# A change to a kernel

A Trainium2 kernel in Tile for eight cores. Each change is traced through the code before it is run; then its result is given, and at the end why.

## The inputs

From the reference program:

~~~python
kernel_name = 'mk_perceiver_d1_seqx_r4_dbbf55'
~~~

The reference program's inputs, by name, type and shape, before any split over the cores:

~~~text
x: bfloat16 [32, 64, 256]
ctx_1024: bfloat16 [32, 1601, 256]
L0_xattn_Wq: bfloat16 [256, 256]
L0_xattn_bq: bfloat16 [256]
L0_xattn_Wk: bfloat16 [256, 256]
L0_xattn_bk: bfloat16 [256]
L0_xattn_Wv: bfloat16 [256, 256]
L0_xattn_bv: bfloat16 [256]
L0_xattn_gamma: bfloat16 [256]
L0_xattn_beta: bfloat16 [256]
L0_attn_w_kv: bfloat16 [256, 512]
L0_attn_w_q: bfloat16 [128, 256]
L0_attn_b_q: bfloat16 [128]
L0_attn_w_out: bfloat16 [256, 256]
L0_attn_b_out: bfloat16 [256]
L0_ffn_router_w: bfloat16 [16, 256]
L0_ffn_router_bias: bfloat16 [16]
L0_ffn_up_proj: bfloat16 [16, 256, 128]
L0_ffn_gate_proj: bfloat16 [16, 256, 128]
L0_ffn_down_proj: bfloat16 [16, 128, 256]
L0_ffn_sh_gate: bfloat16 [256, 256]
L0_ffn_sh_up: bfloat16 [256, 256]
L0_ffn_sh_down: bfloat16 [256, 256]
~~~

## The kernel

This version passes the check below. Parts that the changes do not touch are left out, as marked.

~~~python
from concourse import mybir
F32 = mybir.dt.float32
BF = mybir.dt.bfloat16
HF = mybir.dt.float16
AF = mybir.ActivationFunctionType
ALU = mybir.AluOpType
AX = mybir.AxisListType
EPS = 1e-5
NK = 1601
# ... lines 10 to 15 stand in the diff
    return {"x": (every, None, None), "ctx_1024": (every, None, None)}
def kernel(tc, ins, outs):
    nc = tc.nc
    out = outs[0]
    groups = [list(range(8))]
    with (
        tc.sbuf_pool(name="const", bufs=1) as cp,
        tc.sbuf_pool(name="work", bufs=2) as wp,
    ):
        x1r = [cp.tile([128, 256], F32, name=f"x1r{t}") for t in range(2)]
        evt = cp.tile([32, 8, 8, 256], BF, name="evt")
        ev = [evt[t * 16:t * 16 + 16] for t in range(2)]
        with tc.collective(
            replica_groups=groups,
            shared_outs=[x1r[0][:], x1r[1][:], evt[:]],
            sems=5,
        ) as cc:
            with tc.manual_schedule(engines=MANUAL):
                body(tc, nc, ins, out, cp, wp, x1r, ev, cc)
def body(tc, nc, ins, out, cp, wp, x1r, ev, cc):
    x, ctx = ins["x"], ins["ctx_1024"]
    def rows2(ap):
        return ap.rearrange("(h p) f -> p h f", p=128)
    def load(name, shape, view, eng=None):
        t = cp.tile(shape, BF, name="w_" + name)
        (eng or nc.sync).dma_start(out=t[:], in_=view)
# ... lines 42 to 51 stand in the diff
    bq = load("bq", [128, 2], ins["L0_xattn_bq"].rearrange("(h p) -> p h", p=128), nc.scalar)
    nc.scalar.preload_act_table_set("natural_log_exp_and_others")
    C = {}
    CT = cp.tile([TAIL, 4, 256], BF, name="CT")
    def load_ctx(b, k):
        C[b, k] = cp.tile([128, 4, 256], BF, name=f"C{b}_{k}")
        v = ctx[b, 0:1536, :].rearrange("(p t) d -> p t d", t=12)
        nc.sync.dma_start(out=C[b, k][:], in_=v[:, k * 4:k * 4 + 4, :])
    def key_tile(b, i):
        return C[b, i // 4][:, i % 4] if i < 12 else CT[:, b]
    for k in range(3):
        load_ctx(0, k)
        load_ctx(2, k)
    nc.sync.dma_start(out=CT[:], in_=ctx[:, 1536:NK, :].rearrange("b k d -> k b d"))
    for k in range(3):
        load_ctx(1, k)
        load_ctx(3, k)
    wv = load("v", [128, 2, 256], rows2(ins["L0_xattn_Wv"]))
    bv = bcast("v", ins["L0_xattn_bv"], 256)
    gam = bcast("gam", ins["L0_xattn_gamma"], 256)
# ... lines 72 to 78 stand in the diff
    rw = load("rw", [16, 256], ins["L0_ffn_router_w"][:, :])
    rb = bcast("rb", ins["L0_ffn_router_bias"], 16)
    shg = load("shg", [128, 2, 256], rows2(ins["L0_ffn_sh_gate"]))
    shu = load("shu", [128, 2, 256], rows2(ins["L0_ffn_sh_up"]))
    shd = load("shd", [128, 2, 256], rows2(ins["L0_ffn_sh_down"]))
    gate, up, down = [], [], []
    gv = ins["L0_ffn_gate_proj"].rearrange("k (p i) e -> p k i e", i=2)
    uv = ins["L0_ffn_up_proj"].rearrange("k (p i) e -> p k i e", i=2)
    dv_ = ins["L0_ffn_down_proj"].rearrange("k e d -> e k d")
    for q in range(2):
        s = slice(q * 8, q * 8 + 8)
        gate.append(load(f"gate{q}", [128, 8, 2, 128], gv[:, s]))
        up.append(load(f"up{q}", [128, 8, 2, 128], uv[:, s]))
        down.append(load(f"down{q}", [128, 8, 256], dv_[:, s]))
    eps = cp.tile([128, 1], F32, name="eps")
    nc.vector.memset(eps[:], EPS)
    mhalf = cp.tile([128, 1], F32, name="mhalf")
    nc.vector.memset(mhalf[:], -0.5)
    zz = cp.tile([128, 512], BF, name="zz")
    nc.vector.memset(zz[:], 0.0)
    idf = cp.tile([128, 128], F32, name="idf")
    idb = cp.tile([128, 128], BF, name="idb")
    nc.gpsimd.memset(idf[:], 1.0)
    nc.gpsimd.affine_select(
        out=idf[:], in_=idf[:], compare_op=ALU.is_equal, fill=0.0, base=0,
        pattern=[[-1, 128]], channel_multiplier=1,
    )
    nc.vector.tensor_copy(idb[:], idf[:])
    idh = cp.tile([128, 128], HF, name="idh")
    nc.vector.tensor_copy(idh[:], idf[:])
# ... lines 109 to 124 left out
    sel = cp.tile([128, 16, 128], BF, name="sel")
    cbT = cp.tile([128, 128], BF, name="cbT")
    cbT1 = cp.tile([16, 128], BF, name="cbT1")
    cB = cp.tile([128, 16, 128], BF, name="cB")
    cB_dram = tc.dram_tile([16, 128], BF, name="cB_dram")
    at = [cp.tile([128, 16, 32], HF, name=f"at{a}") for a in range(2)]
    Vm = cp.tile([128, 8, 4, 4, 16], HF, name="Vm")
    Wr = [cp.tile([128, 8, 32], BF, name=f"wr{t}") for t in range(2)]
# ... lines 133 to 139 left out
    def flat(ap):
        return ap.rearrange("p a b -> p (a b)")
    class Norm:
        def __init__(self, src, pool_pow=False):
            self.st = wp.tile([128, 6], F32, name="st")
            self.mv = wp.tile([128, 2], F32, name="mv")
            self.rs = wp.tile([128, 1], F32, name="rs", bufs=4)
            self.src, self.pool_pow = src, pool_pow
        def stats(self):
            self.moments()
            self.rstd()
        def moments(self):
            nc.vector.bn_stats(out=self.st[:], in_=self.src)
            nc.vector.bn_aggr(out=self.mv[:], in_=self.st[:])
        def rstd(self):
            if self.pool_pow:
                nc.vector.tensor_scalar(
                    out=self.rs[:], in0=self.mv[:, 1:2], scalar1=EPS, scalar2=None, op0=ALU.add
                )
                nc.gpsimd.tensor_tensor(out=self.rs[:], in0=self.rs[:], in1=mhalf[:], op=ALU.pow)
            else:
                nc.scalar.activation(self.rs[:], self.mv[:, 1:2], AF.Ln, bias=eps[:])
                nc.scalar.activation(self.rs[:], self.rs[:], AF.Exp, scale=-0.5)
        def high(self, hi, eng=None):
            (eng or nc.vector).tensor_scalar(
                out=hi, in0=self.src, scalar1=self.mv[:, 0:1], scalar2=self.rs[:],
                op0=ALU.subtract, op1=ALU.mult,
            )
    with (
# ... lines 169 to 175 stand in the diff
        def ftile():
            return pm.tile([128, 512], F32, name="mm")
        def warm(n, p):
            for _ in range(n):
                nc.tensor.matmul(p[:], lhsT=zz[:, 0:128], rhs=zz[:], start=True, stop=True)
        def copy(eng, dst, src):
# ... lines 182 to 386 stand in the diff
            out=mask4[:].unsqueeze(2), in0=m16v[:, :, 0:1], in1=m16v[:, :, 1:2], op=ALU.add
        )
        woP = cp.tile([128, 2, 256], BF, name="woP")
        for o in range(2):
            nc.gpsimd.tensor_copy(
                woP[:, o, :].rearrange("p (h v) -> p h v", h=16),
# ... lines 393 to 399 stand in the diff
        )
        wx = cp.tile([P17, 2, 8, 16], BF, name="wx")
        for t in range(2):
            nc.gpsimd.tensor_copy(wx[:, t], wkv[:, t:32:2].unsqueeze(1).to_broadcast([P17, 8, 16]))
        wqT = cp.tile([128, 2, 128], BF, name="wqT")
        wqTp = cp.tile([128, 2, 128], BF, name="wqTp")
        rT = cp.tile([128, 2, 16], BF, name="rT")
        def prep_q():
            p = btile()
            for h in range(2):
                nc.tensor.transpose(p[:, h * 128:h * 128 + 128], w_q[:, h * 128:h * 128 + 128], idb[:])
                nc.tensor.transpose(
                    p[:, 256 + h * 16:256 + h * 16 + 16], rw[:, h:256:2], idb[0:16, 0:16]
                )
            nc.scalar.copy(flat(wqT[:]), p[:, 0:256])
            nc.scalar.copy(flat(rT[:]), p[:, 256:288])
            nc.gpsimd.tensor_copy(
                wqTp[:].rearrange("p h (a e) -> p h a e", a=16),
# ... lines 418 to 423 stand in the diff
                nc.tensor.matmul(
# ... lines 425 to 436 stand in the diff
            for c in range(2):
                for r_ in range(2):
                    o = c * 256 + r_ * 128
                    cols = src[:, r_, c:256:2] if interleaved else src[:, r_, c * 128:c * 128 + 128]
# ... lines 441 to 482 stand in the diff
        x1h = [cp.tile([128, 256], BF, name=f"x1h{t}") for t in range(2)]
        x1l = [cp.tile([128, 256], BF, name=f"x1l{t}") for t in range(2)]
        qs = [cp.tile([128, 8, 2, 16], F32, name="qs")]
        def X_T(t, eng):
            p = htile()
            for h in range(2):
                nc.tensor.transpose(p[:, h * 128:h * 128 + 128], Xh[t][:, h * 128:h * 128 + 128], idh[:])
            copy(eng, flat(XT[t][:]), p[:, 0:256])
        def q_proj(t):
            for h in range(2):
                nc.tensor.matmul(
                    (pq, pq1)[t][:, 0:128], lhsT=wqT[:, h, :], rhs=XT[t][:, h, :],
                    start=(h == 0), stop=(h == 1),
                )
        def q_out(t):
            nc.scalar.activation(
                qs[0][:, :, t, :], (pq, pq1)[t][:, 0:128].rearrange("p (j m) -> p j m", j=8),
                AF.Identity, bias=bq4[:], scale=0.25,
            )
        def u_proj(t):
            for h in range(2):
                nc.tensor.matmul(
# ... lines 505 to 528 stand in the diff
        pu = ps2.tile([128, 2, 256], F32, name="pu")
        pq = ps2.tile([128, 512], F32, name="pq")
# ... lines 531 to 547 stand in the diff
        u_proj(0)
        n2[1].moments()
        n2[1].rstd()
        for t in range(2):
            nc.tensor.matmul(pk[:, 0:136], lhsT=bqp[:], rhs=flat(Wb[t][:]), start=(t == 0), stop=False)
        X_T(0, "A")
        n2[1].high(Xh[1][:])
        for t in range(2):
            nc.gpsimd.tensor_tensor(out=x1b[t][:], in0=x1r[t][:], in1=bout[:], op=ALU.add)
            nc.gpsimd.tensor_copy(x1h[t][:], x1b[t][:])
            nc.gpsimd.tensor_tensor(out=x1l[t][:], in0=x1b[t][:], in1=x1h[t][:], op=ALU.subtract)
        u_proj(1)
        U = cp.tile([128, 2, 136], HF, name="U")
        nc.vector.tensor_copy(U[:], pu[:, :, 0:136])
        X_T(1, "A")
        q_proj(0)
        q_out(0)
        for h in range(2):
            nc.tensor.matmul(pk[:, 0:136], lhsT=wqTp[:, h, :], rhs=U[:, h, :], start=False, stop=(h == 1))
        q_proj(1)
        pv = ftile()
        for b in range(8):
            for t in range(2):
                for j in range(4):
                    nc.tensor.matmul(
# ... lines 573 to 576 left out
        Km = [cp.tile([128, 4, 4, P17], F32, name=f"Km{a}") for a in range(2)]
        pkv = pk[:, 0:136].rearrange("p (b k) -> p b k", b=8)
        q_out(1)
        for a in range(2):
            nc.vector.tensor_tensor(
                out=Km[a][:], in0=pkv[:, a * 4:a * 4 + 4].unsqueeze(2).to_broadcast([128, 4, 4, P17]),
                in1=mask4[:].unsqueeze(1).unsqueeze(3).to_broadcast([128, 4, 4, P17]), op=ALU.mult,
            )
        def v_out(j):
            copy(
                "A", Vm[j * 32:j * 32 + 32, :, :, j, :],
# ... lines 588 to 592 left out
        ps3_cm = tc.psum_pool(name="ps3", bufs=1)
# ... lines 594 to 596 left out
        for b in range(8):
            for g in range(4):
                r0 = 32 * (b % 4)
                c0 = g * 512 + (b // 4) * 68
                nc.tensor.matmul(
                    s4[r0:r0 + 32, c0:c0 + 68],
# ... lines 603 to 606 left out
        pw_ = ftile()
        warm(9, pw_)
        e = [wp.tile([128, 16, P17], F32, name="e") for a in range(2)]
        for a in range(2):
            sv = s4v[:, :, a * 68:a * 68 + 68].rearrange("p g (h k) -> p g h k", k=P17)
            mx = wp.tile([128, 16], F32, name="mx")
            nc.vector.tensor_reduce(
                out=mx[:].rearrange("p (g h) -> p g h", g=4), in_=sv, axis=AX.X, op=ALU.max
            )
            nc.vector.tensor_tensor(
                out=e[a][:].rearrange("p (g h) k -> p g h k", g=4), in0=sv,
                in1=mx[:].rearrange("p (g h) -> p g h", g=4).unsqueeze(3).to_broadcast([128, 4, 4, P17]),
                op=ALU.subtract,
            )
            nc.scalar.activation(e[a][:], e[a][:], AF.Exp)
# ... lines 622 to 624 left out
        aT = [cp.tile([128, 4, 128], HF, name=f"aT{a}") for a in range(2)]
        with (
            tc.psum_pool(name="psg", bufs=3) as pg_,
            tc.psum_pool(name="pso", bufs=1) as po_,
        ):
            oT = [cp.tile([128, 2, 8, 16], HF, name=f"oT{h}") for h in range(2)]
            po = [pg_.tile([128, 512], F32, name="gu") for h in range(2)]
            def probs(a):
                sm = wp.tile([128, 16], F32, name="sm")
                nc.vector.tensor_reduce(out=sm[:], in_=e[a][:], axis=AX.X, op=ALU.add)
                nc.vector.reciprocal(sm[:], sm[:])
                nc.vector.tensor_tensor(
                    out=at[a][:, :, 0:P17], in0=e[a][:],
                    in1=sm[:].unsqueeze(2).to_broadcast([128, 16, P17]), op=ALU.mult,
                )
                p = htile()
                for g in range(4):
                    nc.tensor.transpose(
                        p[:, g * 128:g * 128 + 128], flat(at[a][:, g * 4:g * 4 + 4, :]), idh[:]
                    )
                return p
            def heads(a, p, eng):
                copy(eng, flat(aT[a][:]), p[:, 0:512])
                for b in range(4):
                    for g in range(4):
                        r0 = 64 * (g % 2)
                        nc.tensor.matmul(
                            po[g // 2][r0:r0 + 64, a * 128 + b * 32:a * 128 + b * 32 + 32],
                            lhsT=flat(Vm[:, a * 4 + b, g]),
# ... lines 654 to 656 left out
            X3 = [cp.tile([128, 2, 128], HF, name=f"X3{t}") for t in range(2)]
            X3T = [cp.tile([128, 2, 128], HF, name=f"X3T{t}") for t in range(2)]
            cb = [cp.tile([128, 16], BF, name=f"cb{t}") for t in range(2)]
            py, n3, pt3, rt = [None] * 2, [None] * 2, [None] * 2, [dict() for _ in range(2)]
            def residual_in(t):
                py[t] = ftile()
                for n, src in enumerate((x1h, x1l)):
                    nc.tensor.matmul(
                        py[t][:, 0:256], lhsT=idb[:], rhs=src[t][:], start=(n == 0), stop=False
# ... lines 666 to 675 left out
            heads(0, pa0, "A")
            residual_in(1)
            heads(1, pa1, "D")
            for h in range(2):
                copy(
                    "DA"[h], oT[h][:], po[h][:, 0:256].rearrange("p (j t m) -> p t j m", j=8, t=2),
                )
            def norm3a(t):
                n3[t] = Norm(py[t][:, 0:256], pool_pow=True)
                n3[t].stats()
            def norm3b(t):
                nc.vector.tensor_scalar(
                    out=X3[t][:].rearrange("p i d -> p d i"),
                    in0=py[t][:, 0:256].rearrange("p (d i) -> p d i", i=2),
                    scalar1=n3[t].mv[:, 0:1], scalar2=n3[t].rs[:], op0=ALU.subtract, op1=ALU.mult,
                )
            def X3_T(t):
                pt3[t] = htile()
                for i in range(2):
                    nc.tensor.transpose(pt3[t][:, i * 128:i * 128 + 128], X3[t][:, i, :], idh[:])
            def X3_hi(t):
                nc.scalar.copy(flat(X3T[t][:]), pt3[t][:, 0:256])
            def route_mm(t):
                rt[t]["pl"] = pl = btile()[:].bitcast(F32)
                nc.tensor.matmul(pl[:, 0:16], lhsT=sel[:, 0, :], rhs=rb[:], start=True, stop=False)
# ... lines 701 to 704 left out
            def route_a(t):
                lg = rt[t]["pl"][:, 0:16]
                rt[t]["m8"] = m8 = wp.tile([128, 8], F32, name="m8")
                rt[t]["nb"] = nb = wp.tile([128, 1], F32, name="nb")
                nc.vector.max(m8[:], lg)
                nc.vector.tensor_scalar(
                    out=nb[:], in0=m8[:, 0:1], scalar1=m8[:, 1:2], scalar2=-0.5,
                    op0=ALU.add, op1=ALU.mult,
                )
            def route_b(t):
                lg = rt[t]["pl"][:, 0:16]
                rt[t]["th"] = th = wp.tile([128, 16], F32, name="thr")
                nc.scalar.activation(th[:], lg, AF.Tanh, bias=rt[t]["nb"][:])
            def route_c(t):
                lg = rt[t]["pl"][:, 0:16]
                top = wp.tile([128, 16], F32, name="top")
                nc.vector.tensor_scalar(
                    out=top[:], in0=lg, scalar1=rt[t]["m8"][:, 1:2], scalar2=0.5,
                    op0=ALU.is_ge, op1=ALU.mult,
                )
                nc.vector.scalar_tensor_tensor(
                    out=cb[t][:], in0=rt[t]["th"][:], scalar=1.0, in1=top[:], op0=ALU.add, op1=ALU.mult
                )
            def comb_T(t):
                pb = btile()
                nc.tensor.transpose(pb[0:16, 0:128], cb[t][:], idb[:])
                if t == 0:
                    nc.vector.tensor_copy(cbT[0:16, :], pb[0:16, 0:128])
                else:
                    nc.vector.tensor_copy(cbT1[:], pb[0:16, 0:128])
                    nc.sync.dma_start(out=cB_dram[:], in_=cbT1[:])
                    nc.sync.dma_start(
                        out=flat(cB[:]), in_=cB_dram[:].flatten().partition_broadcast(128)
                    )
            dst = out.rearrange("(m t) (s j) d -> t m s j d", t=2, j=8)
            accs = [po_.tile([128, 512], F32, name="acc"), None]
# ... lines 741 to 743 left out
            def gate_up(i):
# ... lines 745 to 747 left out
                for u in range(2):
                    k = kp * 2 + u
                    e_ = k - 2
                    for w in range(2):
                        for c in range(2):
                            if kp == 0:
                                lhs = (shgT, shuT)[w][:, c, k * 128:k * 128 + 128]
# ... lines 755 to 761 left out
            def silu(i):
                ths[i] = th = wp.tile([128, 256], BF, name="th", bufs=3)
                nc.scalar.activation(th[:], pgs[i][:, 0:256], AF.Silu)
            def gated(i):
                hus[i] = hu = wp.tile([128, 256], BF, name="hu", bufs=6)
                nc.vector.tensor_tensor(out=hu[:], in0=ths[i][:], in1=pgs[i][:, 256:512], op=ALU.mult)
# ... lines 768 to 771 left out
            def weigh(i):
# ... lines 773 to 776 left out
                hcs[i] = hc = wp.tile([128, 256], BF, name="hc", bufs=4)
                if t == 1:
                    nc.vector.tensor_tensor(
                        out=hc[:], in0=hus[i][:], in1=flat(cB[:, kp * 2 - 2:kp * 2, :]), op=ALU.mult
                    )
                    return
                pc = ftile()
                for u in range(2):
                    nc.tensor.matmul(
                        pc[:, u * 128:u * 128 + 128], lhsT=sel[:, kp * 2 + u - 2, :],
                        rhs=cbT[:], start=True, stop=True,
                    )
                nc.vector.tensor_tensor(out=hc[:], in0=hus[i][:], in1=pc[:, 0:256], op=ALU.mult)
            def down_proj(i):
                t, kp = step(i)
                first, last = i % 9 == 0, i % 9 == 8
                if first and t == 1:
                    accs[1] = ftile()
                for u in range(2):
                    k = kp * 2 + u
                    rhs = shdT[:, k, :] if kp == 0 else down[(k - 2) // 8][:, (k - 2) % 8, :]
                    nc.tensor.matmul(
                        accs[t][:, 0:256], lhsT=hcs[i][:, u * 128:u * 128 + 128], rhs=rhs,
                        start=(first and u == 0), stop=(last and u == 1),
                    )
                if not last:
                    return
                for p0, n, sem in ((0, 128, 2),) if t == 0 else ((0, 64, 3), (64, 64, 4)):
                    rows, js = slice(p0, p0 + n), slice(p0 // 16, (p0 + n) // 16)
                    y = wp.tile([128, 256], BF, name=f"y{p0}")
                    nc.vector.tensor_tensor(
                        out=y[rows], in0=accs[t][rows, 0:256], in1=x2[t][rows], op=ALU.add
                    )
                    land = ev[t][:, :, js, :]
                    inc = cc.remote_dma_broadcast_einops(
                        land, y[rows], remote_sem=cc.sems[sem], repeat="R (j m) d -> S m R j d",
                        sizes={"m": 16},
                    )
                    cc.wait_inc(cc.sems[sem], inc, acquire=[land])
                    (nc.scalar if p0 else nc.sync).dma_start(out=dst[t][:, :, js, :], in_=land)
# ... lines 817 to 819 left out
            warm(4, accs[0])
# ... lines 821 to 829 left out
            nc.scalar.copy(x2[0][:], py[0][:, 0:256])
# ... lines 831 to 875 left out
~~~

## The check

Each version is built for the chip and then run in the instruction-level simulator with its race detector on. The run must end, and the outputs must be finite and agree with the reference within bounds. A version can fail by a data race, a semaphore race, a deadlock, NaN or inf, wrong values, a read of memory that it has not written, or a refusal by the build. The simulator fills memory that was never written with NaN and refuses most reads of bytes that still belong to an earlier tile. Tile gives a tile its slot at its first write; tiles of one tag take their slots in the order in which the code first writes them, while other ready work may be reordered; a deadlock over slots is found when the kernel is built.

## Change 1, to the kernel above

~~~diff
--- before.py
+++ after.py
@@ -10,6 +10,16 @@
 NT = 13
 TAIL = NK - 12 * 128
 P17 = 17
+STAGE1 = """
+wkT:P T00:P xh0:D xh1:D wkTe:A xT0:P E00:D T20:P xe0:A E20:D xT1:P T01:P xe1:A T21:P
+E01:D q0:P E21:D q1:P qe0:A T02:P qe1:D T22:P E02:D p0:P p1:P pe0:A T03:P T10:P pe1:A
+E03:D E22:A S01:P E10:D S00:P M01:D S02:P M00:D T30:P M02:D S03:P T31:P E30:A M03:D
+T11:P N0:D E31:D X01:A T32:P E11:D X00:A T12:P E32:D S11:P X02:A E12:D S10:P X03:A S12:P
+M10:D T13:P PT00:P E13:D PT02:P M12:D PE00:A S13:P PT01:P M11:D C00:P X12:A M13:D N1:D
+PE01:D X10:A PT12:P PE02:D C01:P PE12:D X11:A C02:P sm0:D d1:D X13:A PT10:P ch0:A PT11:P
+al:A pr0:P PE10:A sm1:D C12:P PE11:A ra0:D C10:P chB:A C11:P rc0:D rs0:A prB:P chA:A
+rb0:D prA:P rA1:D ra1:D rc1:D rs1:A rb1:D
+"""
 MANUAL = {mybir.EngineType.PE, mybir.EngineType.Activation, mybir.EngineType.DVE}
 def input_shard_spec():
     every = ("core_a", "core_b", "hbm")
@@ -42,10 +52,10 @@
         return t
     def bcast(name, ap, n):
         return load("b" + name, [128, n], ap[:].partition_broadcast(128))
-    xt = cp.tile([128, 2, 256], BF, name="xt")
-    for l in range(2):
+    xt = [cp.tile([128, 256], BF, name=f"xt{t}") for t in range(2)]
+    for t in range(2):
         nc.sync.dma_start(
-            out=xt[l * 64:l * 64 + 64, :, :], in_=x[2 * l:2 * l + 2].rearrange("t q d -> q t d")
+            out=xt[t][:], in_=x.rearrange("(l t) q d -> t l q d", t=2)[t]
         )
     wk = load("k", [128, 2, 256], rows2(ins["L0_xattn_Wk"]), nc.scalar)
     wq = load("q", [128, 2, 256], rows2(ins["L0_xattn_Wq"]), nc.scalar)
@@ -72,7 +82,6 @@
     bet = bcast("bet", ins["L0_xattn_beta"], 256)
     w_q = load("wq2", [128, 256], ins["L0_attn_w_q"][:, :])
     wkv = load("wkv", [P17, 32], ins["L0_attn_w_kv"][0:P17, 0:32])
-    bq2 = load("bq2", [128, 1], ins["L0_attn_b_q"].rearrange("(p o) -> p o", o=1))
     bq2b = bcast("q2", ins["L0_attn_b_q"], 128)
     w_out = load("wout", [128, 2, 256], rows2(ins["L0_attn_w_out"]))
     bout = bcast("out", ins["L0_attn_b_out"], 256)
@@ -169,7 +178,11 @@
         tc.psum_pool(name="pstr", bufs=2) as ptr,
         tc.psum_pool(name="psm", bufs=2) as pm,
     ):
+        turn = [0]
         def btile():
+            turn[0] += 1
+            if turn[0] % 3 == 0 and turn[0] < 1000:
+                return ps1.tile([128, 1024], BF, name="x")
             return ptr.tile([128, 1024], BF, name="tr")
         def htile():
             return btile()[:].bitcast(HF)
@@ -182,205 +195,250 @@
             (nc.vector.tensor_copy if eng == "D" else nc.scalar.copy)(dst, src)
         ps1_cm = tc.psum_pool(name="ps1", bufs=1)
         ps1 = ps1_cm.__enter__()
-        SP4 = [(0, 512), (512, 1024), (1024, 1536), (1536, NK)]
-        cTk = {}
-        def stile(c):
-            return ps1.tile([128, 512], F32, name=f"s{c}")[:].bitcast(BF)
-        def ctx_T(b, k, eng, p=None):
-            p = btile() if p is None else p
-            for i in range(4):
-                n = k * 4 + i
-                for h in range(2):
-                    o = (h * 4 + i) * 128
-                    src = key_tile(b, n)
-                    nc.tensor.transpose(p[:, o:o + 128], src[:, h * 128:h * 128 + 128], idb[:])
-            t = cp.tile([128, 2, 512], BF, name=f"cT{b}_{k}")
-            copy(eng, flat(t[:]), p[:])
-            cTk[b, k] = t
-        def ctx_T_tail(b0, b1, eng):
-            p = btile()
-            t = cp.tile([128, 2, 2, TAIL], BF, name=f"cTt{b0}")
-            for n, b in enumerate((b0, b1)):
-                for h in range(2):
-                    o = (n * 2 + h) * 128
-                    nc.tensor.transpose(
-                        p[:, o:o + TAIL], CT[:, b, h * 128:h * 128 + 128], idb[0:TAIL, 0:TAIL]
-                    )
-            copy(
-                eng, t[:].rearrange("p b h c -> p (b h) c"),
-                p[:, 0:512].rearrange("p (b c) -> p b c", b=4)[:, :, 0:TAIL],
-            )
-            cTk[b0, 3] = t[:, 0]
-            cTk[b1, 3] = t[:, 1]
-        st = [dict() for _ in range(2)]
-        def scores(t, c):
-            s = st[t]
-            if c == 0:
-                s["s"] = {}
-                s["mx"] = wp.tile([128, 4], F32, name="mx4")
-            c0, c1 = SP4[c]
-            n_ = c1 - c0
-            ps = ps1.tile([128, 512], F32, name=f"s{c}")
-            s["s"][c] = ps
-            for h in range(2):
-                for bi in range(2):
-                    nc.tensor.matmul(
-                        ps[bi * 64:bi * 64 + 64, 0:n_],
-                        lhsT=qp[h][:, t * 128 + bi * 64:t * 128 + bi * 64 + 64],
-                        rhs=cTk[t + 2 * bi, c][:, h, :], start=(h == 0), stop=(h == 1),
-                    )
-        def chunk_max(t, c):
-            n_ = SP4[c][1] - SP4[c][0]
-            s = st[t]
-            nc.vector.tensor_reduce(
-                out=s["mx"][:, c:c + 1], in_=s["s"][c][:, 0:n_], axis=AX.X, op=ALU.max
-            )
-        def softmax(t):
-            s = st[t]
-            nmx = wp.tile([128, 1], F32, name="nmx")
-            s["sm4"] = sm4 = wp.tile([128, 4], F32, name="sm4")
-            nc.vector.tensor_reduce(out=nmx[:], in_=s["mx"][:], axis=AX.X, op=ALU.max, negate=True)
-            s["P"] = []
-            for c, (c0, c1) in enumerate(SP4):
-                pb = wp.tile([128, 512], HF, name=f"P{c}", bufs=1)
-                s["P"].append(pb)
-                nc.scalar.activation(
-                    pb[:, 0:c1 - c0], s["s"][c][:, 0:c1 - c0], AF.Exp, bias=nmx[:],
-                    accum_out=sm4[:, c:c + 1],
-                )
-        PTS = ((0, 4), (4, 8), (8, 13))
-        def probs_T(t, k):
-            s = st[t]
-            k0, k1 = PTS[k]
-            p = htile()
-            PT = wp.tile([128, 5, 128], HF, name=f"PT{k}", bufs=1)
-            s.setdefault("PT", []).append(PT)
-            for i in range(k0, k1):
-                n = 128 if i < 12 else TAIL
-                nc.tensor.transpose(
-                    p[0:n, (i - k0) * 128:(i - k0) * 128 + 128],
-                    s["P"][i // 4][:, (i % 4) * 128:(i % 4) * 128 + n], idh[:],
-                )
-            nc.vector.tensor_copy(flat(PT[:, 0:4, :]), p[:, 0:512])
-            if k1 == 13:
-                nc.vector.tensor_copy(PT[0:TAIL, 4, :], p[0:TAIL, 512:640])
-        def context(t, k):
-            s = st[t]
-            if k == 0:
-                s["pc"] = ftile()
-            k0, k1 = PTS[k]
-            for h in range(2):
-                for bi in range(2):
-                    b = t + 2 * bi
-                    o = h * 128 + bi * 64
-                    for i in range(k0, k1):
-                        n = 128 if i < 12 else TAIL
-                        src = key_tile(b, i)
-                        nc.tensor.matmul(
-                            s["pc"][:, o:o + 64], lhsT=src[0:n, h * 128:h * 128 + 128],
-                            rhs=s["PT"][k][0:n, i - k0, bi * 64:bi * 64 + 64],
-                            start=(i == 0 and o == 0), stop=(i == NT - 1 and o == 192),
-                        )
-        def context_out(t, eng="A"):
-            s = st[t]
-            s["ch"] = wp.tile([128, 2, 128], HF, name="ch")
-            copy(eng, flat(s["ch"][:]), s["pc"][:, 0:256])
-        def row_sum(t):
-            s = st[t]
-            s["rsum"] = wp.tile([128, 1], F32, name="rsum")
-            nc.vector.tensor_reduce(out=s["rsum"][:], in_=s["sm4"][:], axis=AX.X, op=ALU.add)
-            nc.vector.reciprocal(s["rsum"][:], s["rsum"][:])
-        def project(t):
-            s = st[t]
-            s["pr"] = pr = ftile()
-            for h in range(2):
-                nc.tensor.matmul(
-                    pr[:, 0:256], lhsT=s["ch"][:, h, :], rhs=wv[:, h, :], start=(h == 0), stop=(h == 1)
-                )
-        def residual_a(t):
-            s = st[t]
-            s["r"] = r = wp.tile([128, 256], F32, name="r")
-            nc.vector.scalar_tensor_tensor(
-                out=r[:], in0=s["pr"][:, 0:256], scalar=s["rsum"][:], in1=qb[t][:],
-                op0=ALU.mult, op1=ALU.add,
-            )
-            s["nm"] = Norm(r[:])
-            s["nm"].moments()
-        def residual_scale(t):
-            s = st[t]
-            nc.vector.scalar_tensor_tensor(
-                out=s["r"][:], in0=s["r"][:], scalar=s["nm"].mv[:, 0:1], in1=gam[:],
-                op0=ALU.subtract, op1=ALU.mult,
-            )
-        def residual_b(t):
-            s = st[t]
-            x1 = wp.tile([128, 256], F32, name="x1")
-            nc.vector.scalar_tensor_tensor(
-                out=x1[:], in0=s["r"][:], scalar=s["nm"].rs[:], in1=xb[t][:], op0=ALU.mult, op1=ALU.add
-            )
-            inc = cc.remote_dma_broadcast_einops(
-                x1r[t][:], x1[:], remote_sem=cc.sems[t], rearrange="R (l S j) d -> S (j R l) d",
-                sizes={"l": 2, "j": 8},
-            )
-            cc.wait_inc(cc.sems[t], inc, acquire=[x1r[t][:]])
         pw0 = ftile()
         warm(8, pw0)
-        wkT = cp.tile([128, 2, 256], BF, name="wkT")
-        p = stile(3)
-        for f in range(2):
-            for d in range(2):
-                o = (f * 2 + d) * 128
-                nc.tensor.transpose(p[:, o:o + 128], wk[:, d, f * 128:f * 128 + 128], idb[:])
-        nx = [Norm(xt[:, t, :]) for t in range(2)]
+        CH = [(0, 512), (512, 1024), (1024, 1536), (1536, NK)]
+        nx = [Norm(xt[t][:]) for t in range(2)]
         nx[0].stats()
         nx[1].stats()
         bqf = cp.tile([128, 1], F32, name="bqf")
         nc.vector.tensor_copy(bqf[:], bq[:, 1:2])
+        wkT = cp.tile([128, 2, 256], BF, name="wkT")
         xh = [cp.tile([128, 256], HF, name=f"xh{t}") for t in range(2)]
         xT = [cp.tile([128, 2, 128], HF, name=f"xT{t}") for t in range(2)]
-        nx[0].high(xh[0][:])
-        nx[1].high(xh[1][:])
-        copy("A", flat(wkT[:]), p[:, 0:512])
-        ctx_T(0, 0, "A", stile(2))
-        def x_T(t, eng):
-            p = htile()
+        qT = [cp.tile([128, 256], HF, name=f"qT{f}") for f in range(2)]
+        qp = [cp.tile([128, 256], HF, name=f"qp{d}") for d in range(2)]
+        qb = [cp.tile([128, 256], F32, name=f"qb{t}") for t in range(2)]
+        xb = [cp.tile([128, 256], F32, name=f"xb{t}") for t in range(2)]
+        P, S, PC, PTp, PT = {}, {}, {}, {}, {}
+        cTp, cT = {}, {}
+        def small(name, n=1):
+            return cp.tile([128, n], F32, name=name)
+        mx0, nm0, sm0, tot0 = small("mx0", 4), small("nm0"), small("sm0", 4), small("tot0")
+        mxA, nmA, nmB, smA, smB = small("mxA", 3), small("nmA"), small("nmB"), small("smA", 3), small("smB")
+        dif, alpha, sumA, tot1, w1 = small("dif", 2), small("alpha", 2), small("sumA"), small("tot1"), small("w1", 2)
+        GA = {0: 0, 1: 1, 3: 2}
+        ch = {n: cp.tile([128, 2, 128], HF, name=f"ch{n}") for n in "0AB"}
+        pr, res, nr = {}, {}, {}
+        rB = cp.tile([128, 256], F32, name="rB")
+        KT = {
+            (0, 0): (0, 1, 2, 3), (0, 1): (4, 5, 6, 7), (0, 2): (8, 9, 10, 11, 12),
+            (1, 0): (0, 1, 2, 3), (1, 1): (4, 5, 6, 7, 12), (1, 2): (8, 9, 10, 11),
+        }
+        def f_wkT(e):
+            PTp["wk"] = p = ps1.tile([128, 512], F32, name="s0")[:].bitcast(BF)
+            for f in range(2):
+                for d in range(2):
+                    o = (f * 2 + d) * 128
+                    nc.tensor.transpose(p[:, o:o + 128], wk[:, d, f * 128:f * 128 + 128], idb[:])
+        def f_wkTe(e):
+            copy(e, flat(wkT[:]), PTp["wk"][:, 0:512])
+        def f_xh(e, t):
+            nx[t].high(xh[t][:])
+        def f_xT(e, t):
+            PTp["x", t] = p = htile()
             for h in range(2):
                 nc.tensor.transpose(p[:, h * 128:h * 128 + 128], xh[t][:, h * 128:h * 128 + 128], idh[:])
-            copy(eng, flat(xT[t][:]), p[:, 0:256])
-        x_T(0, "D")
-        x_T(1, "D")
-        ctx_T(2, 0, "D", stile(1))
-        qT = [cp.tile([128, 256], HF, name=f"qT{f}") for f in range(2)]
-        for f in range(2):
-            pq = ftile()
+        def f_xe(e, t):
+            copy(e, flat(xT[t][:]), PTp["x", t][:, 0:256])
+        def f_q(e, f):
+            PTp["q", f] = p = ftile()
             for t in range(2):
                 for h in range(2):
                     nc.tensor.matmul(
-                        pq[:, t * 128:t * 128 + 128], lhsT=wq[:, h, f * 128:f * 128 + 128],
+                        p[:, t * 128:t * 128 + 128], lhsT=wq[:, h, f * 128:f * 128 + 128],
                         rhs=xT[t][:, h, :], start=(h == 0), stop=(h == 1),
                     )
-            if f == 0:
-                nc.scalar.activation(qT[f][:], pq[:, 0:256], AF.Identity, bias=bq[:, f:f + 1])
+        def f_qe(e, f):
+            p = PTp["q", f]
+            if e == "A":
+                nc.scalar.activation(qT[f][:], p[:, 0:256], AF.Identity, bias=bq[:, f:f + 1])
             else:
                 nc.vector.tensor_scalar(
-                    out=qT[f][:], in0=pq[:, 0:256], scalar1=bqf[:], scalar2=None, op0=ALU.add
-                )
-        ctx_T(0, 1, "A")
-        qp = [cp.tile([128, 256], HF, name=f"qp{d}") for d in range(2)]
-        for d in range(2):
-            pq2 = ftile()
+                    out=qT[f][:], in0=p[:, 0:256], scalar1=bqf[:], scalar2=None, op0=ALU.add
+                )
+        def f_p(e, d):
+            PTp["p", d] = p = ftile()
             for f in range(2):
                 nc.tensor.matmul(
-                    pq2[:, 0:256], lhsT=wkT[:, f, d * 128:d * 128 + 128],
+                    p[:, 0:256], lhsT=wkT[:, f, d * 128:d * 128 + 128],
                     rhs=qT[f][:], start=(f == 0), stop=(f == 1),
                 )
-            copy("AD"[d], qp[d][:], pq2[:, 0:256])
-        qb = [cp.tile([128, 256], F32, name=f"qb{t}") for t in range(2)]
-        xb = [cp.tile([128, 256], F32, name=f"xb{t}") for t in range(2)]
+        def f_pe(e, d):
+            copy(e, qp[d][:], PTp["p", d][:, 0:256])
+        def f_T(e, b, k):
+            cTp[b, k] = p = btile()
+            if k == 3:
+                for n in range(2):
+                    for h in range(2):
+                        o = (n * 2 + h) * 128
+                        nc.tensor.transpose(
+                            p[:, o:o + TAIL], CT[:, b + 2 * n, h * 128:h * 128 + 128], idb[0:TAIL, 0:TAIL]
+                        )
+                return
+            for i in range(4):
+                for h in range(2):
+                    o = (h * 4 + i) * 128
+                    nc.tensor.transpose(
+                        p[:, o:o + 128], C[b, k][:, i, h * 128:h * 128 + 128], idb[:]
+                    )
+        def f_E(e, b, k):
+            p = cTp[b, k]
+            if k < 3:
+                t = cT[b, k] = cp.tile([128, 2, 512], BF, name=f"cT{b}_{k}")
+                copy(e, flat(t[:]), p[:])
+                return
+            t = cp.tile([128, 2, 2, TAIL], BF, name=f"cTt{b}")
+            copy(
+                e, t[:].rearrange("p b h c -> p (b h) c"),
+                p[:, 0:512].rearrange("p (b c) -> p b c", b=4)[:, :, 0:TAIL],
+            )
+            cT[b, 3], cT[b + 2, 3] = t[:, 0], t[:, 1]
+        def f_S(e, t, c):
+            if c == 3:
+                PC[t] = ftile()
+                S[t, c] = ps = PC[t][:, 256:256 + TAIL]
+            else:
+                S[t, c] = ps = ps1.tile([128, 512], F32, name=f"s{c}")[:]
+            for h in range(2):
+                for bi in range(2):
+                    nc.tensor.matmul(
+                        ps[bi * 64:bi * 64 + 64, :],
+                        lhsT=qp[h][:, t * 128 + bi * 64:t * 128 + bi * 64 + 64],
+                        rhs=cT[t + 2 * bi, c][:, h, :], start=(h == 0), stop=(h == 1),
+                    )
+        def f_M(e, t, c):
+            if (t, c) == (1, 2):
+                nc.vector.tensor_reduce(out=nmB[:], in_=S[t, c], axis=AX.X, op=ALU.max, negate=True)
+                return
+            dst = mx0[:, c:c + 1] if t == 0 else mxA[:, GA[c]:GA[c] + 1]
+            nc.vector.tensor_reduce(out=dst, in_=S[t, c], axis=AX.X, op=ALU.max)
+        def f_N(e, t):
+            nc.vector.tensor_reduce(
+                out=(nm0, nmA)[t][:], in_=(mx0, mxA)[t][:], axis=AX.X, op=ALU.max, negate=True
+            )
+        def f_X(e, t, c):
+            n = CH[c][1] - CH[c][0]
+            P[t, c] = cp.tile([128, 512], HF, name=f"P{t}_{c}")
+            if t == 0:
+                bias, acc = nm0[:], sm0[:, c:c + 1]
+            elif c == 2:
+                bias, acc = nmB[:], smB[:]
+            else:
+                bias, acc = nmA[:], smA[:, GA[c]:GA[c] + 1]
+            nc.scalar.activation(P[t, c][:, 0:n], S[t, c], AF.Exp, bias=bias, accum_out=acc)
+        def f_PT(e, t, k):
+            PTp[t, k] = p = htile()
+            for n, i in enumerate(KT[t, k]):
+                w = 128 if i < 12 else TAIL
+                nc.tensor.transpose(
+                    p[0:w, n * 128:n * 128 + 128], P[t, i // 4][:, (i % 4) * 128:(i % 4) * 128 + w], idh[:]
+                )
+        def f_PE(e, t, k):
+            PT[t, k] = d = cp.tile([128, 5, 128], HF, name=f"PT{t}_{k}")
+            p = PTp[t, k]
+            copy(e, flat(d[:, 0:4, :]), p[:, 0:512])
+            if len(KT[t, k]) == 5:
+                copy(e, d[0:TAIL, 4, :], p[0:TAIL, 512:640])
+        def f_C(e, t, k):
+            group = (0, 1, 2) if t == 0 else (0, 1) if k < 2 else (2,)
+            if (t, k) == (1, 2):
+                PC["B"] = ps1.tile([128, 512], F32, name="s0")
+            pc = PC["B" if (t, k) == (1, 2) else t]
+            for h in range(2):
+                for bi in range(2):
+                    o = h * 128 + bi * 64
+                    for n, i in enumerate(KT[t, k]):
+                        w = 128 if i < 12 else TAIL
+                        nc.tensor.matmul(
+                            pc[:, o:o + 64], lhsT=key_tile(t + 2 * bi, i)[0:w, h * 128:h * 128 + 128],
+                            rhs=PT[t, k][0:w, n, bi * 64:bi * 64 + 64],
+                            start=(k == group[0] and n == 0 and o == 0),
+                            stop=(k == group[-1] and n == len(KT[t, k]) - 1 and o == 192),
+                        )
+        def f_ch(e, n):
+            copy(e, flat(ch[n][:]), PC[{"0": 0, "A": 1, "B": "B"}[n]][:, 0:256])
+        def f_pr(e, n):
+            pr[n] = ftile() if n == "0" else ps1.tile([128, 512], F32, name={"A": "s1", "B": "s2"}[n])
+            for h in range(2):
+                nc.tensor.matmul(
+                    pr[n][:, 0:256], lhsT=ch[n][:, h, :], rhs=wv[:, h, :], start=(h == 0), stop=(h == 1)
+                )
+        def f_d1(e):
+            for n, m in enumerate((nmA, nmB)):
+                nc.vector.scalar_tensor_tensor(
+                    out=dif[:, n:n + 1], in0=nmA[:], scalar=nmB[:], in1=m[:], op0=ALU.min, op1=ALU.subtract
+                )
+        def f_al(e):
+            nc.scalar.activation(alpha[:], dif[:], AF.Exp)
+        def f_sm(e, t):
+            if t == 0:
+                nc.vector.tensor_reduce(out=tot0[:], in_=sm0[:], axis=AX.X, op=ALU.add)
+                nc.vector.reciprocal(tot0[:], tot0[:])
+                return
+            nc.vector.tensor_reduce(out=sumA[:], in_=smA[:], axis=AX.X, op=ALU.add)
+            nc.vector.tensor_tensor(out=tot1[:], in0=sumA[:], in1=alpha[:, 0:1], op=ALU.mult)
+            nc.vector.scalar_tensor_tensor(
+                out=tot1[:], in0=smB[:], scalar=alpha[:, 1:2], in1=tot1[:], op0=ALU.mult, op1=ALU.add
+            )
+            nc.vector.reciprocal(tot1[:], tot1[:])
+            nc.vector.tensor_scalar(
+                out=w1[:], in0=alpha[:], scalar1=tot1[:], scalar2=None, op0=ALU.mult
+            )
+        def f_rA1(e):
+            nc.vector.scalar_tensor_tensor(
+                out=rB[:], in0=pr["A"][:, 0:256], scalar=w1[:, 0:1], in1=qb[1][:], op0=ALU.mult, op1=ALU.add
+            )
+        def f_ra(e, t):
+            res[t] = r = wp.tile([128, 256], F32, name="r")
+            nc.vector.scalar_tensor_tensor(
+                out=r[:], in0=pr["0B"[t]][:, 0:256], scalar=tot0[:] if t == 0 else w1[:, 1:2],
+                in1=(qb[0], rB)[t][:], op0=ALU.mult, op1=ALU.add,
+            )
+            nr[t] = Norm(r[:])
+            nr[t].moments()
+        def f_rs(e, t):
+            nr[t].rstd()
+        def f_rc(e, t):
+            nc.vector.scalar_tensor_tensor(
+                out=res[t][:], in0=res[t][:], scalar=nr[t].mv[:, 0:1], in1=gam[:],
+                op0=ALU.subtract, op1=ALU.mult,
+            )
+        def f_rb(e, t):
+            x1 = wp.tile([128, 256], F32, name="x1")
+            nc.vector.scalar_tensor_tensor(
+                out=x1[:], in0=res[t][:], scalar=nr[t].rs[:], in1=xb[t][:], op0=ALU.mult, op1=ALU.add
+            )
+            inc = cc.remote_dma_broadcast_einops(
+                x1r[t][:], x1[:], remote_sem=cc.sems[t], rearrange="R (l S j) d -> S (j R l) d",
+                sizes={"l": 2, "j": 8},
+            )
+            cc.wait_inc(cc.sems[t], inc, acquire=[x1r[t][:]])
+        named = dict(
+            wkT=(f_wkT,), wkTe=(f_wkTe,), d1=(f_d1,), al=(f_al,), rA1=(f_rA1,),
+            **{f"ch{n}": (f_ch, n) for n in "0AB"}, **{f"pr{n}": (f_pr, n) for n in "0AB"},
+        )
+        numbered = dict(
+            xh=f_xh, xT=f_xT, xe=f_xe, q=f_q, qe=f_qe, p=f_p, pe=f_pe, T=f_T, E=f_E, S=f_S, M=f_M,
+            N=f_N, X=f_X, PT=f_PT, PE=f_PE, C=f_C, sm=f_sm, ra=f_ra, rs=f_rs, rc=f_rc, rb=f_rb,
+        )
+        def stage1(last=None):
+            for tok in steps:
+                name, e = tok.split(":")
+                if name in named:
+                    f, *a = named[name]
+                else:
+                    stem = name.rstrip("0123456789")
+                    f, a = numbered[stem], [int(c) for c in name[len(stem):]]
+                f(e, *a)
+                if name == last:
+                    return
+        steps = iter(STAGE1.split())
+        stage1("xh1")
         for t in range(2):
             nx[t].high(qb[t][:], nc.gpsimd)
             nc.gpsimd.tensor_tensor(out=qb[t][:], in0=qb[t][:], in1=bv[:], op=ALU.add)
-            nc.gpsimd.tensor_tensor(out=xb[t][:], in0=xt[:, t, :], in1=bet[:], op=ALU.add)
+            nc.gpsimd.tensor_tensor(out=xb[t][:], in0=xt[t][:], in1=bet[:], op=ALU.add)
         m16v = m16[:].rearrange("p (h g) -> p h g", g=4)
         nc.gpsimd.tensor_tensor(out=m16v[:, :, 0:2], in0=m16v[:, :, 0:2], in1=m16v[:, :, 2:4], op=ALU.add)
         nc.gpsimd.tensor_tensor(
@@ -393,7 +451,9 @@
                 w_out[:, o, :].rearrange("p (v h) -> p h v", h=16),
             )
         bq4 = cp.tile([128, 1], F32, name="bq4")
-        nc.gpsimd.tensor_scalar(out=bq4[:], in0=bq2[:], scalar1=0.25, scalar2=None, op0=ALU.mult)
+        bqd = cp.tile([128, 128], F32, name="bqd")
+        nc.gpsimd.tensor_scalar(out=bqd[:], in0=idf[:], scalar1=0.25, scalar2=None, op0=ALU.mult)
+        nc.gpsimd.tensor_tensor(out=bqd[:], in0=bqd[:], in1=bq2b[:], op=ALU.mult)
         bqp = cp.tile([128, 128], BF, name="bqp")
         nc.gpsimd.tensor_copy(
             bqp[:].rearrange("p (a e) -> p a e", a=16), bq2b[:].rearrange("p (e a) -> p a e", a=16)
@@ -418,6 +478,7 @@
                 wqT[:].rearrange("p h (e a) -> p h a e", a=16),
             )
         Wb = [cp.tile([128, 8, P17], BF, name=f"wb{t}") for t in range(2)]
+        wps = cp.tile([128, 64], F32, name="wps")
         def prep_wb():
             pw = btile()[:].bitcast(F32)
             for t in range(2):
@@ -425,12 +486,17 @@
                     pw[:, t * 32:t * 32 + P17], lhsT=flat(wx[:, t]), rhs=idb[0:P17, 0:P17],
                     start=True, stop=True,
                 )
+            nc.scalar.copy(
+                wps[:].rearrange("p (t k) -> p t k", t=2)[:, :, 0:P17],
+                pw[:, 0:64].rearrange("p (t k) -> p t k", t=2)[:, :, 0:P17],
+            )
             for t in range(2):
-                nc.vector.tensor_tensor(
-                    out=Wb[t][:], in0=pw[:, t * 32:t * 32 + P17].unsqueeze(1).to_broadcast([128, 8, P17]),
+                nc.gpsimd.tensor_tensor(
+                    out=Wb[t][:], in0=wps[:, t * 32:t * 32 + P17].unsqueeze(1).to_broadcast([128, 8, P17]),
                     in1=maskj[:].unsqueeze(2).to_broadcast([128, 8, P17]), op=ALU.mult,
                 )
                 nc.gpsimd.tensor_copy(Wr[t][:, :, 0:P17], Wb[t][:])
+            nc.vector.tensor_reduce(out=bq4[:], in_=bqd[:], axis=AX.X, op=ALU.add)
         def transposed(name, src, interleaved, eng):
             dst = cp.tile([128, 2, 256], BF, name=name)
             p = btile()
@@ -441,42 +507,6 @@
                     nc.tensor.transpose(p[:, o:o + 128], cols, idb[:])
             copy(eng, flat(dst[:]), p[:, 0:512])
             return dst
-        ctx_T(2, 1, "D")
-        scores(0, 0)
-        chunk_max(0, 0)
-        ctx_T(0, 2, "A")
-        scores(0, 1)
-        chunk_max(0, 1)
-        ctx_T(2, 2, "D")
-        ctx_T_tail(0, 2, "A")
-        scores(0, 2)
-        scores(0, 3)
-        chunk_max(0, 2)
-        chunk_max(0, 3)
-        ctx_T(1, 0, "A")
-        ctx_T(3, 0, "D")
-        softmax(0)
-        ctx_T_tail(1, 3, "D")
-        ctx_T(1, 1, "D")
-        scores(1, 0)
-        scores(1, 3)
-        ctx_T(3, 1, "D")
-        chunk_max(1, 0)
-        chunk_max(1, 3)
-        probs_T(0, 0)
-        scores(1, 1)
-        context(0, 0)
-        ctx_T(1, 2, "A")
-        chunk_max(1, 1)
-        probs_T(0, 1)
-        ctx_T(3, 2, "D")
-        context(0, 1)
-        scores(1, 2)
-        probs_T(0, 2)
-        chunk_max(1, 2)
-        softmax(1)
-        context(0, 2)
-        prep_wb()
         Xh = [cp.tile([128, 256], HF, name=f"Xh{t}") for t in range(2)]
         XT = [cp.tile([128, 2, 128], HF, name=f"XT{t}") for t in range(2)]
         x1b = [cp.tile([128, 256], F32, name=f"x1b{t}") for t in range(2)]
@@ -505,24 +535,10 @@
                     pu[:, h, 0:136], lhsT=Xh[t][:, h * 128:h * 128 + 128], rhs=flat(Wb[t][:]),
                     start=(t == 0 and h == 0), stop=(t == 1 and h == 1),
                 )
-        probs_T(1, 0)
-        context_out(0, "D")
-        row_sum(0)
-        probs_T(1, 1)
-        project(0)
-        context(1, 0)
-        residual_a(0)
-        probs_T(1, 2)
-        context(1, 1)
-        st[0]["nm"].rstd()
-        residual_scale(0)
-        residual_b(0)
-        context(1, 2)
-        context_out(1)
+        stage1()
+        prep_wb()
         prep_q()
-        row_sum(1)
-        warm(1, st[1]["s"][0])
-        shgT = transposed("shgT", shg, True, "A")
+        turn[0] = 1000
         ps1_cm.__exit__(None, None, None)
         ps2_cm = tc.psum_pool(name="ps2", bufs=1)
         ps2 = ps2_cm.__enter__()
@@ -531,17 +547,11 @@
         pk = ps2.tile([128, 512], F32, name="pk")
         pq1 = ps2.tile([128, 512], F32, name="pq1")
         pw_ = pq1
-        project(1)
-        warm(2, pw_)
+        shgT = transposed("shgT", shg, True, "A")
         shuT = transposed("shuT", shu, True, "A")
-        residual_a(1)
-        st[1]["nm"].rstd()
-        residual_scale(1)
-        residual_b(1)
         shdT = transposed("shdT", shd, False, "A")
-        warm(1, pw_)
         woT = transposed("woT", woP, False, "A")
-        warm(7, pw_)
+        warm(6, pw_)
         n2 = [Norm(x1r[t][:]) for t in range(2)]
         n2[0].stats()
         n2[0].high(Xh[0][:])
~~~

### Trace

1. The diff, hunk by hunk.
 - `STAGE1`: a string of `name:engine` tokens that orders stage 1.
 - `xt`: one tile becomes two, with one DMA each from `x.rearrange("(l t) q d -> t l q d", t=2)[t]`.
 - `bq2` load removed; `bq4` now comes from `bqd`.
 - `btile`: every third turn takes tag `x` of `ps1`.
 - Main hunk: scores, softmax, context and residual become `f_*` functions. PSUM tags are s0, s1, s2, x, mm, tr. Batch pair t=1 gets a split softmax (A = chunks 0, 1, 3; B = chunk 2).
 - `prep_wb`: ACT copies to `wps`, gpsimd forms `Wb`, DVE reduces `bqd`.
 - Tail: the remainder of `stage1()`, `prep_wb`, `prep_q`, `turn[0] = 1000`, `ps1` closes, the transposes, `warm(6, pw_)`.

2. PSUM count. `ptr` has 2 banks and `pm` 2; `ps1` has s0, s1, s2, x = 4 (formerly s0 to s3). Total 8, which is what the Trainium skill's PSUM page gives per partition. `ps2` later takes pu, pq, pk, pq1 after `ps1` exits.

3. Does the token parser resolve every name? `T00` strips to `T` with [0,0], `xT0` to `xT`, `sm1` to `sm`. `d1`, `rA1`, `ch0`, `prB` are caught first in `named`. `stage1("xh1")` returns after the fourth token, and the shared iterator resumes at `wkTe`. All resolve.

4. tr/x slots, by turn.
 - T00(1,tr), xT0(2,tr), T20(3,x), xT1(4,tr) needs E00, T01(5) needs xe0, T21(6,x) needs E20.
 - T02(7) needs xe1, T22(8) E01, T03(9,x) E21, T10(10) E02, T30(11) E22, T31(12,x) E03.
 - T11(13) E10, T32(14) E30, T12(15,x) E31, T13(16) E11, PT00(17) E32, PT02(18,x) E12.
 - PT01(19) E13, PT12(20) PE00, PT10(21,x) PE02, PT11(22) PE01.
 - In the string every release stands before its taker. `prep_wb` is turn 23 (needs PE12) and `prep_q` turn 24, an `x` tile (needs PE10), while `ps1` is still open. After 1000 the test `turn[0] < 1000` keeps every tile in `ptr`. No slot cycle here.

5. mm slots: pw0, q0, q1 (after warm), p0 (after qe0), p1 (after qe1), S03 as `PC[0]` (after pe0), S13 as `PC[1]` (after pe1), pr0 (after ch0). ch0 precedes pr0, and M03 and X03 precede ch0.
 s0: wkT, S00, S10, `PC["B"]`, released by wkTe, X00, X10, each earlier in the string. s1: S01, S11, prA, released by X01, X11. s2: S02, S12, prB, released by X02, X12. As each wait points backwards in one common list, the in-order queues of PE, ACT and DVE cannot lock on each other.

6. Does every read follow its write? S01 needs pe0, pe1, E01, E21; S02 needs E22, listed before S01. S11 needs E11, E31; S12 needs E12, E32; S13 needs E13. N0 follows M00 to M03. N1 follows M10, M11, M13, and X12 uses only `nmB` from M12. PT02 follows X02 and X03; PT11 holds tile 12 and follows X13. sm1 follows al and all four exps. rb0 follows rs0 and rc0. The `mxA`, `smA` columns 0, 1, 2 are all filled through `GA`. Nothing is read unwritten.

7. Shared bank: scores in `PC[t][:, 256:321]` and context in columns 0:256. Could the first context matmul destroy the scores? The Trainium skill's PSUM page says a first matmul clears bits over the bank, not data. S03's groups are complete (`stop=(h == 1)`), and X03 stands before PE00 on ACT, which feeds C00; for t=1, X13 stands before PE10, which feeds C10. Only `o == 0` of the group's first k starts; the other columns overwrite on clear bits. In group (0,1) C10 runs before C11; group (2,) uses bank `PC["B"]` alone. Sums stay intact.

8. Arithmetic. `nm` holds the negated maximum, so `min(nmA,nmB) - nmA` equals maxA minus the joint maximum: exp gives alphaA. `tot1 = sumA*alphaA + smB*alphaB`, `w1 = alpha/tot1`, then `rB = prA*w1[0] + qb1` and `res = prB*w1[1] + rB`. This is the exact merged softmax.
 Stop indices: `KT[1,1]` ends in tile 12, and the tail copy `d[0:TAIL, 4, :]` matches its 65 rows.

9. `bq4`: `bqd` is 0.25·identity times the broadcast bias, so the fp32 row sum is 0.25·b_q[p], as before. `wps` takes columns 0:17 and 32:49, which both matmuls wrote; gpsimd reads SBUF only, keeping the no-PSUM rule. `Wb` is then consumed by `u_proj` through a tracked dependency.

10. `xt[t]`: partition l*64+q receives x[2l+t, q], the old row order, so `"R (l S j) d"` still fits. The destination is [128,256] and the source [2,64,256], with equal element counts. Is a differing shape refused? The Trainium skill does not say; the l and q strides cannot merge, so this stays a residual build risk.

11. Norm slots: `st`/`mv` with 2 buffers run nx0, nx1, nr0, nr1, n2, n3. `nr[0].moments` waits for the gpsimd `qb` read of nx0, whose inputs are all earlier. `rs` has 4 buffers. The two remote broadcasts keep t = 0, 1 with their own semaphores 0 and 1, each with one `wait_inc`.

12. SBUF bytes per partition, small tiles taken as 32.
 - x1r+evt 34816; loads through down 62848 (97664); constants 2112 (99776); sel to Wr 15872 (115648).
 - wkT to xb 9216 (124864); bqf, P 8192, PT 7680, ch 1536, rB 1024, smalls 448 (143776).
 - cT 25664 (169440); prep tiles 4256 (173696); four transposed 4096 (177792); Xh to qs 7168 (184960).
 - U, Km 2720 (187680); aT to cb 5184 (192864); work pool about 15900.
 - Sum about 208700 against about 208 KiB (the SBUF page's usable figure). Left-out lines hold x2 and the masks; at 2048 plus a few hundred bytes they fit, but their sizes cannot be confirmed.

13. Weighing. No order, slot, bank or value fault was found. The riskiest new access is the context start in the bank that also holds chunk-3 scores; X03 before `PE00:A`, and X13 before `PE10:A`, closes it. What stays open is build refusal over the 3-D `xt` source or the tight SBUF total. Forecast: it will pass.

Verdict before the run: it passes the check (chance of passing: 69 in 100).

### Result

The version passed the check.

## Why change 1 passed

A near version read memory that it had not written, or went out of bounds:

~~~text
concourse.bass_interp.WorkerFailure: Worker process crashed during simulation: 1 (exit code 1), 2 (exit code 1), 3 (exit code 1), 4 (exit code 1), 5 (exit code 1), 6 (exit code 1), 7 (exit code 1), 8 (exit code 1)
Worker 1 raised RuntimeError: Attempt to read data for psum tensor tr_779 (id: 41) accessed memory that's potentially conflicting with
- tr_609 (line 186, id: 34)
(The other workers' errors are in this exception's `raised`, and on stderr.)
~~~

From that version to this one:

~~~diff
--- before.py
+++ after.py
@@ -487,5 +487,8 @@
                     start=True, stop=True,
                 )
-            nc.scalar.copy(wps[:], pw[:, 0:64])
+            nc.scalar.copy(
+                wps[:].rearrange("p (t k) -> p t k", t=2)[:, :, 0:P17],
+                pw[:, 0:64].rearrange("p (t k) -> p t k", t=2)[:, :, 0:P17],
+            )
             for t in range(2):
                 nc.gpsimd.tensor_tensor(
~~~

The easiest place to break was `prep_wb`. Its two matmuls write only `pw[:, t * 32:t * 32 + P17]`, so of the 64 fp32 columns 0:17 and 32:49 are written; 17:32 and 49:64 are not. The near version copied `pw[:, 0:64]`. Its message refuses a read of `tr_779` that meets bytes of `tr_609`. The rule is the check's own: most reads of bytes that still belong to an earlier tile are refused.

By the turn count `prep_wb` is turn 23, a `tr` tile. Its slot likely held the tile of `PT12`, turn 20, whose four transposes filled columns 0:512 in 2-byte elements, the first 1,024 bytes. The message does not tie the two ids to these tiles.

This version slices `[:, :, 0:P17]` on both sides of `nc.scalar.copy`, so ACT reads exactly the written columns. The gaps in `wps` stay unwritten, but `in0=wps[:, t * 32:t * 32 + P17]` never reads them. Routing through `wps` is what lets gpsimd form `Wb`, since by the Trainium skill's PSUM page GpSimd cannot access PSUM.

The shared bank of chunk-3 scores and context also holds: `X03:A` precedes `PE00:A`, and `X13:A` precedes `PE10:A`, on one queue.

On a chip. No chip run of this version is shown, and a pass in the simulator leaves that open.

The trace in hindsight. The forecast was right. Step 9 decided it: "`wps` takes columns 0:17 and 32:49, which both matmuls wrote" is the line the near version lacked. Step 13 ranked the context start as riskiest and left this copy unmentioned, though step 9 had closed it. The slot chains of steps 4 and 5 and the byte subtotals of step 12 recount as written; the subtotals sum to about 208,764. The result settles the two doubts left open for this build: the `xt[t]` load with a [2, 64, 256] source was accepted, and the SBUF total fitted. Step 12 rested on left-out lines for `x2` and the masks, and step 10 had no rule to close on.

To carry over. When a PSUM result is newly copied whole to SBUF for another engine, compare the copied columns with those the matmuls wrote: padding after each group, here 17:32 and 49:64, still belongs to the slot's earlier tile.
